# A change to a kernel

A Trainium2 kernel in raw Bass. Each change is traced through the code before it is run; then its result is given, and at the end why.

## The inputs

The reference program's inputs, by name, type and shape:

~~~text
x: float32 [32, 128, 128]
ctx_1024: float32 [32, 77, 128]
mask_1x1xSxS2_fk1: float32 [1, 1, 128, 77]
L0_attn_w_qkv: float32 [128, 3072]
L0_attn_w_gates: float32 [128, 16]
L0_attn_w_out: float32 [1024, 128]
L0_xattn_wq: float32 [128, 128]
L0_xattn_bq: float32 [128]
L0_xattn_wk: float32 [128, 128]
L0_xattn_bk: float32 [128]
L0_xattn_wv: float32 [128, 128]
L0_xattn_bv: float32 [128]
L0_xattn_wo: float32 [128, 128]
L0_xattn_bo: float32 [128]
L0_ffn_Wr: float32 [128, 8]
L0_ffn_W1: float32 [8, 128, 512]
L0_ffn_b1: float32 [8, 512]
L0_ffn_W2: float32 [8, 512, 128]
L0_ffn_b2: float32 [8, 128]
~~~

## The kernel

This version passes the check below. Parts that the changes do not touch are left out, as marked.

~~~python
from contextlib import ExitStack
import concourse.bass as bass
from concourse import mybir
ALU = mybir.AluOpType
ACT = mybir.ActivationFunctionType
AX = mybir.AxisListType
F32 = mybir.dt.float32
BF16 = mybir.dt.bfloat16
I32 = mybir.dt.int32
P = 128
B = 32
H, DH = 16, 64
INNER = H * DH
NCH = INNER // P
SOFTCAP = 50.0
S2 = 77
XD = P // H
NE, FF = 8, 512
NFC = FF // P
REGION = B * P + P
NT = 40
NBUF = 8
AHEAD = 3
ROW = P + 4
PROB, TOKEN = P, P + 1
NOBODY = 8000.0
EPS = 1e-5
HEAD_W = DH + 1
def head_of(wave, k):
    return 8 * (wave // 2) + 2 * k + wave % 2
class Chain:
    def __init__(self, eng, sem, per):
        self.eng, self.sem, self.per = eng, sem, per
    def start(self, batch):
        self.base, self.k = batch * self.per, 0
    def mark(self, ins):
        self.k += 1
        ins.then_inc(self.sem, 1)
    def need(self):
        self.eng.wait_ge(self.sem, self.base + self.k)
    def link(self, ins):
        self.mark(ins)
        self.need()
    def end(self):
        assert self.k == self.per, (self.k, self.per)
def at_least(eng, sem, value):
    if not isinstance(value, int) or value > 0:
        eng.wait_ge(sem, value)
def has(n, low, high):
    return not isinstance(n, int) or low <= n <= high
def run_steps(eng, step, early=lambda: None):
    step(-1, 1)
# ... lines 53 to 63 left out
def decoder_layer(nc, x, xT, ctxT, mask, w_qkv, w_gates, w_out, wq, bq, wk, bk, wv, bv, wo, bo,
                  Wr, W1, b1, W2, b2, out):
    out_rows = out.rearrange("b s d -> (b s) d")
    scratch = nc.dram_tensor("scratch", [NE * REGION + P, ROW], F32, kind="Internal").ap()
    with ExitStack() as ctx:
        def sb(name, shape, dt=F32):
            return ctx.enter_context(nc.sbuf_tensor(name, shape, dt))
        def sem(name):
            return ctx.enter_context(nc.semaphore(name))
        ps = ctx.enter_context(nc.psum_tensor("ps", [P, 8, 512], F32))
# ... lines 74 to 84 left out
        before = sb("before", [P, P])
# ... lines 86 to 115 left out
        k_exp = sb("k_exp", [P, 4, S2])
        v_exp = sb("v_exp", [S2, H, 32])
        logits = sb("logits", [P, H, S2])
        lowest = sb("lowest", [P, H])
        xsum = sb("xsum", [P, H])
        xrec = sb("xrec", [P, H])
        xprobsT = sb("xprobsT", [S2, H, P])
        xattnT = sb("xattnT", [P, P])
        row = [sb(f"row{u}", [P, ROW]) for u in range(2)]
        x2T = sb("x2T", [P, P])
# ... lines 126 to 170 left out
        pool_const, dve_const = sem("pool_const"), sem("dve_const")
        proj_ready, qk_kept, v_kept = sem("proj_ready"), sem("qk_kept"), sem("v_kept")
        scores_ready, tanh_done, exp_done, causal_done = (
            sem("scores_ready"), sem("tanh_done"), sem("exp_done"), sem("causal_done"))
# ... lines 175 to 177 left out
        gates_ready, gates_kept, gate_exp_done = sem("gates_ready"), sem("gates_kept"), sem("gate_exp_done")
# ... lines 179 to 184 left out
        xrec_done, xnorm_done = sem("xrec_done"), [sem(f"xnorm_done{k}") for k in range(2)]
        xpT_ready, xpT_kept, xpT3_kept = sem("xpT_ready"), sem("xpT_kept"), sem("xpT3_kept")
        xav_ready, xattnT_kept = sem("xav_ready"), sem("xattnT_kept")
        y2_ready, y2_kept = sem("y2_ready"), sem("y2_kept")
        x2T_ready, x2T_kept = sem("x2T_ready"), sem("x2T_kept")
# ... lines 190 to 206 left out
        N_FIRST, N_OTHER, N_FFN = 3, 10, 2
        N_POOL_CONST = 21
        N_DVE_CONST = 5
# ... lines 210 to 212 left out
        def _(sp):
            def load_batch(i, u):
                b = 2 * i + u
                if not (isinstance(b, int) and b < 2):
                    at_least(sp, gates_ready, b - 1)
                sp.dma_start(xT_sb[u][:], xT[:, bass.ds(b * P, P)]).then_inc(xT_loaded[u], 16)
                at_least(sp, qkv1_ready, b - 1)
                sp.dma_start(ctx_sb[u][:], ctxT[:, bass.ds(b * S2, S2)]).then_inc(ctx_loaded[u], 16)
                if not (isinstance(b, int) and b < 2):
                    at_least(sp, y_kept, b - 1)
                sp.dma_start(x_sb[u][:], x[bass.ds(b * P, P), :]).then_inc(x_loaded[u], 16)
# ... lines 224 to 260 left out
            def load_tile(jj, k):
                j = NBUF * jj + k
                start = sp.value_load(row_at[0:1, bass.ds(j, 1)], min_val=0, max_val=NE * REGION)
                at_least(sp, stats3_done, j + 1 - NBUF)
                sp.dma_start(trow[k][:], scratch[bass.ds(start, P), :]).then_inc(trow_loaded[k], 16)
# ... lines 266 to 273 left out
        def _(pool):
            def select(out_ap, in_ap, pattern, op, base=0, cm=0, fill=0.0):
                return pool.affine_select(out=out_ap, in_=in_ap, pattern=pattern, compare_op=op,
                                          fill=fill, base=base, channel_multiplier=cm)
            count = [0]
            def const(ins):
                ins.then_inc(pool_const, 1)
                count[0] += 1
            def settle():
                pool.wait_ge(pool_const, count[0])
            for t in (ones, ident, before, head_rows):
                const(pool.memset(t[:], 1.0))
            const(pool.memset(v_exp[:], 0.0))
            const(pool.memset(half_neg[:], -0.5))
            const(pool.iota(falling[:], [[-1, NE]], base=NE, channel_multiplier=0,
# ... lines 289 to 309 left out
            def take_wait():
                pool.sem_inc(pool_passed, 1)
            def step(i, u):
                n = 2 * i + u
                m, r = n - 1, n - 2
                def causal(g):
                    at_least(pool, exp_done, 4 * n + g + 1)
                    take_wait()
                    select(probs[g][:], probs[g][:], [[0, 4], [1, P]], ALU.is_ge, cm=-1).then_inc(causal_done, 1)
                if has(n, 1, B + 1):
                    a, z = (0 if has(n, 1, B) else 1), (2 if has(n, 2, B + 1) else 1)
                    if has(n, 1, B):
                        at_least(pool, stats1_done, m + 1)
# ... lines 323 to 355 left out
            def tile(jj, k):
                j = 4 * jj + k
                pool.wait_ge(stats3_done, j + 1)
                take_wait()
                pool.tensor_scalar(var3[:], mv3[k % 2][:, 1:2], EPS, None, ALU.add).then_inc(pool_3, 1)
                pool.wait_ge(pool_3, j + 1)
                take_wait()
                pool.tensor_tensor(rstd3[k % 2][:], var3[:], half_neg[:, 0:1], ALU.pow).then_inc(rstd3_done, 1)
                pool.wait_ge(x3_done, j + 1)
                take_wait()
                pool.indirect_dma_start(out_rows, bass.IndirectOffsetOnAxis(tok_i[k][:, 0:1], 0), x3[k][:], None,
                                        bounds_check=B * P - 1, oob_is_err=False).then_inc(out_written[k], 16)
# ... lines 368 to 371 left out
        def _(act):
            def step(i, u):
                n = 2 * i + u
                m, r = n - 1, n - 2
                def capped(g):
                    at_least(act, scores_ready, 4 * n + g + 1)
                    nc.scalar.activation(probs[g][:], ps[:, g % 2, :].rearrange("p (h i) -> p h i", h=4), ACT.Tanh,
                                         scale=1.0 / (DH ** 0.5 * SOFTCAP)).then_inc(tanh_done, 1)
                def exped(g):
                    act.wait_ge(tanh_done, 4 * n + g + 1)
                    nc.scalar.activation(probs[g][:], probs[g][:], ACT.Exp, scale=SOFTCAP).then_inc(exp_done, 1)
# ... lines 383 to 397 left out
                if has(n, 1, B):
                    at_least(act, lowest_done, m + 1)
                    for h in range(H // 2):
                        last = nc.scalar.activation(logits[:, h, :], logits[:, h, :], ACT.Exp,
                                                    bias=lowest[:, h:h + 1], scale=-1.0,
                                                    accum_out=xsum[:, h:h + 1])
                    last.then_inc(xexp_done, 1)
                if has(n, -1, B - 2):
                    for half in range(2):
                        at_least(act, proj_ready, 6 * (n + 1) + 5 + half)
                        nc.scalar.copy(v1[1 - u][:, 8 * half:8 * half + 8, 0:DH],
                                       ps[:, 6 + half, :].rearrange("p (h d) -> p h d", d=DH)).then_inc(v_kept, 1)
                if has(n, 0, B - 1):
                    for k in range(2):
                        at_least(act, attnT_ready, 2 * n + k + 1)
                        nc.scalar.copy(attnT[:, 4 * k:4 * k + 4, :],
                                       ps[:, k, :].rearrange("p (c i) -> p c i", c=4)).then_inc(attnT_kept, 1)
                if has(n, 1, B):
                    at_least(act, shifted, m + 1)
                    nc.scalar.activation(logits[:, H // 2:H, :], logits[:, H // 2:H, :], ACT.Exp,
                                         scale=-1.0).then_inc(xexp_done, 1)
                if has(n, 1, B):
                    for g in range(3):
                        at_least(act, xpT_ready, 4 * m + g + 1)
                        nc.scalar.copy(xprobsT[:, 4 * g:4 * g + 4, :],
                                       ps[0:S2, 2 + g, :].rearrange("p (h i) -> p h i", h=4)).then_inc(xpT_kept, 1)
            act.wait_ge(pool_const, N_POOL_CONST)
            run_steps(act, step)
            def gelu(j, k):
                act.wait_ge(hid_ready, j + 1)
                nc.scalar.activation(hid[k % 2][:], ps[:, 2 + k % 2, :], ACT.Gelu).then_inc(gelu_done, 1)
            def keep_hidT(j, k):
                act.wait_ge(hidT_ready, j + 1)
                nc.scalar.copy(hidT[k % 2][:], ps[:, 4 + k % 2, :].rearrange("p (c i) -> p c i", c=NFC)).then_inc(
                    hidT_kept, 1)
            gelu(0, 0)
            for j in range(1, AHEAD):
                gelu(j, j)
                keep_hidT(j - 1, j - 1)
            def tiles(jj):
                for k in range(NBUF):
                    j = NBUF * jj + k
                    if has(j, 0, NT - 1 - AHEAD):
                        gelu(j + AHEAD, k + AHEAD)
                    if has(j, 0, NT - AHEAD):
                        keep_hidT(j + AHEAD - 1, k + AHEAD - 1)
            with act.Fori(0, NT // NBUF - 1) as jj:
                tiles(jj)
            tiles(NT // NBUF - 1)
        @block.vector
        def _(dve):
            S, X, R = Chain(dve, dve_s, 7), Chain(dve, dve_x, 2), Chain(dve, dve_r, 10)
            T = Chain(dve, dve_t, 10 + 12)
            def step(i, u):
                n = 2 * i + u
                m, r = n - 1, n - 2
                has_s, has_x, has_r, has_p = (has(n, 0, B - 1), has(n, 1, B), has(n, 2, B + 1), has(n, -1, B - 2))
                S.start(n)
                X.start(m)
                R.start(r)
                def keep_qk(j):
                    if has_p:
                        at_least(dve, proj_ready, 6 * (n + 1) + j + 1)
                        bank, dst = (2, 3, 6, 7)[j], (qT, kT)[j // 2][1 - u]
                        dve.tensor_copy(dst[:, 4 * (j % 2):4 * (j % 2) + 4, :],
                                        ps[:, bank, :].rearrange("p (c t) -> p c t", c=4)).then_inc(qk_kept, 1)
                av_out = ps[:, 0:2, 0:4 * HEAD_W].rearrange("p g (k d) -> p g k d", d=HEAD_W)
                def over_sums(half):
                    at_least(dve, av_ready, 2 * n + half + 1)
                    S.mark(dve.reciprocal(rsum[:], av_out[:, :, :, DH]))
                def with_gates(half):
                    g = gate[:, 8 * half:8 * half + 8].rearrange("p (k g) -> p g k", g=2)
                    S.need()
                    S.mark(dve.tensor_tensor(rgate[:], rsum[:], g, ALU.mult))
                def normalise(half):
                    dst = attn[:, 512 * half:512 * half + 512].rearrange("p (k g d) -> p g k d", g=2, d=DH)
                    S.need()
                    dve.tensor_tensor(dst, av_out[:, :, :, 0:DH],
                                      rgate[:].unsqueeze(3).broadcast_to([P, 2, 4, DH]),
                                      ALU.mult).then_inc(attn_kept, 1)
                def masked(g):
                    at_least(dve, xscores_ready, 4 * m + g + 1)
                    dve.scalar_tensor_tensor(logits[:, 4 * g:4 * g + 4, :],
                                             ps[:, 2 + g, 0:4 * S2].rearrange("p (h k) -> p h k", h=4),
                                             -(XD ** -0.5), mask_sb[:].unsqueeze(1).broadcast_to([P, 4, S2]),
                                             ALU.mult, ALU.add).then_inc(xscores_kept, 1)
                def minimum(half):
                    heads = slice(8 * half, 8 * half + 8)
                    dve.wait_ge(xscores_kept, 4 * m + 2 * half + 2)
                    low = dve.tensor_reduce(lowest[:, heads], logits[:, heads, :], AX.X, ALU.min)
                    if half == 0:
                        low.then_inc(lowest_done, 1)
                    else:
                        X.mark(low)
                def shift():
                    heads = slice(H // 2, H)
                    X.need()
                    dve.tensor_tensor(logits[:, heads, :], logits[:, heads, :],
                                      lowest[:, heads].unsqueeze(2).broadcast_to([P, H // 2, S2]),
                                      ALU.subtract).then_inc(shifted, 1)
                def over_xsums(half):
                    heads = slice(8 * half, 8 * half + 8)
                    dve.wait_ge(xexp_done, 2 * m + half + 1)
                    if half == 1:
                        X.mark(dve.tensor_reduce(xsum[:, heads], logits[:, heads, :], AX.X, ALU.add))
                        X.need()
                    dve.reciprocal(xrec[:, heads], xsum[:, heads]).then_inc(xrec_done, 1)
                    if half == 1:
                        dve.wait_ge(xrec_done, 2 * m + 2)
                        dve.tensor_tensor(logits[:, heads, :], logits[:, heads, :],
                                          xrec[:, heads].unsqueeze(2).broadcast_to([P, H // 2, S2]),
                                          ALU.mult).then_inc(xnorm_done[1], 1)
                if has_r:
                    at_least(dve, y2_ready, r + 1)
                    dve.wait_ge(x1_bo_done, r + 1)
                    dve.tensor_tensor(y2[:], ps[:, 7, 0:P], x1_bo[:], ALU.add).then_inc(y2_kept, 1)
                    dve.wait_ge(y2_kept, r + 1)
                    R.link(dve.bn_stats(bn[:, 1, :], y2[:]))
                    dve.sem_inc(dve_passed, 1)
                    dve.bn_aggr(mv[:, 1, :], bn[:, 1, :]).then_inc(stats2_done, 1)
                keep_qk(0)
                if has(n, 1, B + 1):
                    at_least(dve, rstd_done, n)
                if has_x:
                    dve.tensor_scalar(x1[1 - u][:], y1[:], mv[:, 0, 0:1], rstd[:, 0:1], ALU.subtract,
                                      ALU.mult).then_inc(x1_done, 1)
                if has_r:
                    at_least(dve, scattered[u], 16 * (i - 1))
                    dve.tensor_scalar(row[u][:, 0:P], y2[:], mv[:, 1, 0:1], rstd[:, 1:2], ALU.subtract,
                                      ALU.mult).then_inc(x2_done, 1)
                keep_qk(1)
                if has_x:
                    at_least(dve, x1T_ready, m + 1)
                    dve.tensor_copy(x1T[:], ps[:, 4, 0:P]).then_inc(x1T_kept, 1)
                if has_r:
                    at_least(dve, x2T_ready, r + 1)
                    dve.tensor_copy(x2T[:], ps[:, 5, 0:P]).then_inc(x2T_kept, 1)
                keep_qk(2)
                if has_r:
                    at_least(dve, router_ready, r + 1)
                    lg = ps[:, 5, 0:NE]
                    R.mark(dve.tensor_reduce(r_max[:], lg, AX.X, ALU.max))
                if has_s:
                    at_least(dve, gate_exp_done, n + 1)
                    S.mark(dve.tensor_scalar(gate_1[:], gate_e[:], 1.0, None, ALU.add))
                if has_r:
                    R.need()
                    R.mark(dve.tensor_scalar(r_low[:], lg, r_max[:, 0:1], None, ALU.subtract))
                    R.mark(dve.scalar_tensor_tensor(r_key[:], lg, r_max[:, 0:1], falling[:], ALU.is_equal, ALU.mult))
                if has_s:
                    S.need()
                    S.mark(dve.reciprocal(gate[:], gate_1[:]))
                if has_r:
                    R.need()
                    R.mark(dve.tensor_reduce(r_first[:], r_key[:], AX.X, ALU.max))
                if has_x:
                    at_least(dve, qkv1_ready, m + 1)
                    dve.tensor_scalar(q1T[:], ps[:, 7, 0:P], bq_sb[:, 0:1], None, ALU.add)
                    dve.scalar_tensor_tensor(k_exp[:], ps[:, 7, P:P + S2].unsqueeze(1).broadcast_to([P, 4, S2]),
                                             bk_sb[:, 0:1], in_group[:].unsqueeze(2).broadcast_to([P, 4, S2]),
                                             ALU.add, ALU.mult)
                    dve.tensor_tensor(v_diag, ps[0:S2, 7, 2 * P:3 * P].rearrange("p (c h d) -> p c h d", c=4, h=4),
                                      bv_sb[:, :].rearrange("p (c h d) -> p c h d", c=4, h=4),
                                      ALU.add).then_inc(qkv1_kept, 1)
                if has_r:
                    R.need()
                    dve.tensor_scalar(one_hot_b[:], falling[:], r_first[:, 0:1], None, ALU.is_equal)
                    dve.tensor_scalar(one_hot[:], falling[:], r_first[:, 0:1], None,
                                      ALU.is_equal).then_inc(one_hot_done, 1)
                if has_s:
                    over_sums(0)
                    with_gates(0)
                    normalise(0)
                if has_r:
                    at_least(dve, place_ready, r + 1)
                    R.mark(dve.tensor_tensor(r_at[:], ps[:, 5, P:P + NE], placed[:], ALU.add))
                if has_x:
                    masked(0)
                if has_r:
                    R.need()
                    dve.tensor_tensor(placed[:], ps[:, 5, P + NE:P + 2 * NE], placed[:], ALU.add).then_inc(place_kept, 1)
                if has_r:
                    dve.wait_ge(one_hot_done, r + 1)
                    R.mark(dve.tensor_tensor(r_pos[:], r_at[:], one_hot[:], ALU.mult))
                if has_x:
                    masked(1)
                    minimum(0)
                    masked(2)
                keep_qk(3)
                if has_r:
                    R.need()
                    R.mark(dve.tensor_reduce(pos_f[:], r_pos[:], AX.X, ALU.add))
                if has_x:
                    masked(3)
                if has_r:
                    R.need()
                    R.mark(dve.tensor_copy(pos_i[u][:], pos_f[:]))
                if has_s:
                    over_sums(1)
                    with_gates(1)
                    normalise(1)
                if has_x:
                    minimum(1)
                    over_xsums(0)
                    shift()
                if isinstance(n, int) and n == B:
                    dve.wait_ge(place_kept, r + 1)
                    dve.tensor_copy(tail_i[:], placed[:]).then_inc(tail_done, 1)
                if has_r:
                    R.mark(dve.tensor_scalar(row[u][:, TOKEN:TOKEN + 1], row[u][:, TOKEN:TOKEN + 1], 2.0 * P, None,
                                             ALU.add))
                    dve.wait_ge(r_exp_done, r + 1)
                    R.need()
                    dve.reciprocal(row[u][:, PROB:PROB + 1], r_sum[:]).then_inc(row_done, 1)
                if has_x:
                    over_xsums(1)
                    at_least(dve, xpT_ready, 4 * m + 4)
                    dve.tensor_copy(xprobsT[:, 12:16, :],
                                    ps[0:S2, 5, :].rearrange("p (h i) -> p h i", h=4)).then_inc(xpT3_kept, 1)
                    X.end()
                if has_s:
                    at_least(dve, y_ready, n + 1)
                    dve.wait_ge(x_loaded[u], 16 * (i + 1))
                    dve.tensor_tensor(y1[:], ps[:, 0, 0:P], x_sb[u][:], ALU.add).then_inc(y_kept, 1)
                    dve.wait_ge(y_kept, n + 1)
                    S.link(dve.bn_stats(bn[:, 0, :], y1[:]))
                    dve.sem_inc(dve_passed, 1)
                    dve.bn_aggr(mv[:, 0, :], bn[:, 0, :]).then_inc(stats1_done, 1)
                    S.end()
                if has_x:
                    at_least(dve, xav_ready, m + 1)
                    dve.tensor_copy(xattnT[:], ps[:, 6, 0:P]).then_inc(xattnT_kept, 1)
                if has_p:
                    at_least(dve, gates_ready, n + 2)
                    dve.tensor_copy(gate_z[:], ps[:, 3, 0:H]).then_inc(gates_kept, 1)
                if has_r:
                    R.end()
            def split_biases():
                dve.wait_ge(b_loaded, 32)
                for w in range(2):
                    T.link(dve.tensor_copy(b_part[w][0][:], b_in[w][:]))
                    T.link(dve.tensor_tensor(b_rest[w][:], b_in[w][:], b_part[w][0][:], ALU.subtract))
                    T.link(dve.tensor_copy(b_part[w][1][:], b_rest[w][:]))
                    T.link(dve.tensor_tensor(b_rest[w][:], b_rest[w][:], b_part[w][1][:], ALU.subtract))
                    T.link(dve.tensor_copy(b_part[w][2][:], b_rest[w][:]))
                dve.memset(ones_3[:], 1.0).then_inc(b_split, 1)
            v_diag = bass.AP(v_exp[:].tensor, v_exp[:].offset, [list(v_exp[:].ap[0]), [P, 4], [32 + XD, 4], [1, XD]])
            dve.wait_ge(pool_const, N_POOL_CONST)
            dve.tensor_reduce(in_group[:], head_rows[:, :].rearrange("p (g k) -> p k g", g=4), AX.X,
                              ALU.add).then_inc(dve_const, 1)
            dve.wait_ge(other_w, 16 * N_OTHER)
            dve.tensor_scalar(mask_sb[:], mask_sb[:], 1.0e9, None, ALU.mult).then_inc(dve_const, 1)
            dve.tensor_copy(before_b[:], before[:]).then_inc(dve_const, 1)
            dve.tensor_copy(ones_b[:], ones[:]).then_inc(dve_const, 1)
            dve.tensor_copy(placed[:], region_of[:]).then_inc(dve_const, 1)
            dve.wait_ge(dve_const, N_DVE_CONST)
            T.start(0)
            run_steps(dve, step, split_biases)
            dve.wait_ge(place_kept, B)
            T.link(dve.tensor_tensor(n_rows[:], placed[:], region_of[:], ALU.subtract))
            T.link(dve.tensor_scalar(n_tiles_i[:], n_rows[:], P - 1.0, None, ALU.add))
            T.link(dve.tensor_scalar(n_tiles_i[:], n_tiles_i[:], P.bit_length() - 1, None, ALU.logical_shift_right))
            T.link(dve.tensor_copy(n_tiles[:], n_tiles_i[:]))
            T.link(dve.tensor_tensor_scan(tile_end[:], ones[:, 0:NE], n_tiles[:], 0.0, ALU.mult, ALU.add))
            def over_tiles(t):
                return t[0:1, :].unsqueeze(1).broadcast_to([1, NT + 1, NE])
            T.link(dve.tensor_tensor(past[:], tile_no[:], over_tiles(tile_end), ALU.is_ge))
            T.link(dve.tensor_reduce(t_exp[:], past[:], AX.X, ALU.add))
            T.link(dve.tensor_tensor(past[:], past[:], over_tiles(n_tiles), ALU.mult))
            T.link(dve.tensor_reduce(t_start[:], past[:], AX.X, ALU.add))
            T.link(dve.tensor_tensor(t_row[:], tile_no[:, :, 0], t_start[:], ALU.subtract))
            T.link(dve.tensor_scalar(t_start[:], t_exp[:], float(REGION), None, ALU.mult))
            T.link(dve.scalar_tensor_tensor(t_row[:], t_row[:], float(P), t_start[:], ALU.mult, ALU.add))
            dve.tensor_scalar(row_at[:], t_row[:], float(NE * REGION), None, ALU.min).then_inc(table_done, 1)
            dve.tensor_scalar(exp_at[:], t_exp[:], NE - 1.0, None, ALU.min).then_inc(table_done, 1)
            T.end()
            def keep_xeT(j, k):
                dve.wait_ge(xeT_ready, j + 1)
                dve.tensor_copy(xeT[k % 2][:], ps[:, k % 2, 0:P]).then_inc(xeT_kept, 1)
            def residual(j, k, use):
                dve.wait_ge(y3_ready, j + 1)
                at_least(dve, x3_done, j - 1)
                dve.scalar_tensor_tensor(y3[k % 2][:], ps[:, 6 + k % 2, 0:P], trow[k][:, PROB:PROB + 1],
                                         trow[k][:, 0:P], ALU.mult, ALU.add).then_inc(y3_kept, 1)
                at_least(dve, out_written[k % 4], 16 * use)
                dve.tensor_copy(tok_i[k % 4][:], trow[k][:, TOKEN:TOKEN + 1])
                dve.wait_ge(y3_kept, j + 1)
                dve.bn_stats(bn3[:], y3[k % 2][:]).then_inc(dve_3, 1)
                dve.wait_ge(dve_3, j + 1)
                dve.sem_inc(dve_passed, 1)
                dve.bn_aggr(mv3[k % 2][:], bn3[:]).then_inc(stats3_done, 1)
            def norm3(j, k):
                dve.wait_ge(rstd3_done, j + 1)
                dve.tensor_scalar(x3[k % 4][:], y3[k % 2][:], mv3[k % 2][:, 0:1], rstd3[k % 2][:, 0:1],
                                  ALU.subtract, ALU.mult).then_inc(x3_done, 1)
            def tiles(jj):
                for k in range(NBUF):
                    j = NBUF * jj + k
                    if has(j, 0, NT - 1 - AHEAD):
                        keep_xeT(j + AHEAD, k + AHEAD)
                    residual(j, k, 2 * jj + k // 4)
                    if has(j, 1, NT):
                        norm3(j - 1, k - 1)
            for j in range(AHEAD):
                keep_xeT(j, j)
            tiles(0)
            with dve.Fori(1, NT // NBUF - 1) as jj:
                tiles(jj)
            tiles(NT // NBUF - 1)
            norm3(NT - 1, NBUF - 1)
        @block.tensor
        def _(pe):
            mm, tr = pe.matmul, pe.transpose
            def step(i, u):
                n = 2 * i + u
                m, r = n - 1, n - 2
                has_s, has_x, has_r, has_p = (has(n, 0, B - 1), has(n, 1, B), has(n, 2, B + 1), has(n, -1, B - 2))
                def scores(g):
                    if g == 0:
                        at_least(pe, qk_kept, 4 * (n + 1))
                        at_least(pe, attnT_kept, 2 * n)
                        at_least(pe, y_kept, n)
                    else:
                        at_least(pe, tanh_done, 4 * n + 2)
                    for k in range(4):
                        for w in range(2):
                            h = head_of(g + w, k)
                            rows = slice(DH * (h % 2), DH * (h % 2) + DH)
                            last = mm(ps[:, w, k * P:(k + 1) * P], kT[u][rows, h // 2, :], qT[u][rows, h // 2, :],
                                      start=True, stop=True)
                            if k == 3:
                                last.then_inc(scores_ready, 1)
                def project(j, chunk=None):
                    if not has_p:
                        return
                    bank = (2, 3, 6, 7, 6, 7)[j]
                    xt = xT_sb[1 - u]
                    if j == 0:
                        pe.wait_ge(xT_loaded[1 - u], 16 * (i + u + 1))
                        at_least(pe, xpT_kept, 3 * (n - 2) + 1)
                    elif j == 1:
                        at_least(pe, gates_kept, n + 1)
                        at_least(pe, xpT_kept, 3 * (n - 2) + 2)
                    elif j == 4:
                        at_least(pe, qk_kept, 4 * (n + 1) + 3)
                    elif j == 5:
                        at_least(pe, qk_kept, 4 * (n + 1) + 4)
                    if j < 4:
                        for c in range(4) if chunk is None else (chunk,):
                            e = (j // 2) * INNER + (4 * (j % 2) + c) * P
                            last = mm(ps[:, bank, c * P:(c + 1) * P], wqkv_sb[:, e:e + P], xt[:], start=True, stop=True)
                    else:
                        e = 2 * INNER + 512 * (j - 4)
                        last = mm(ps[:, bank, :], xt[:], wqkv_sb[:, e:e + 512], start=True, stop=True)
                    if chunk is None or chunk == 3:
                        last.then_inc(proj_ready, 1)
                def weigh(half):
                    if half == 0:
                        at_least(pe, tanh_done, 4 * n + 4)
                        at_least(pe, v_kept, 2 * (n + 1))
                    else:
                        at_least(pe, attn_kept, 2 * n + 1)
                    for w in range(2):
                        g = 2 * half + w
                        at_least(pe, causal_done, 4 * n + g + 1)
                        for k in range(4):
                            last = mm(ps[:, w, k * HEAD_W:(k + 1) * HEAD_W], probs[g][:, k, :],
                                      v1[u][:, head_of(g, k), :], start=True, stop=True)
                    last.then_inc(av_ready, 1)
                def project_out(half):
                    at_least(pe, attnT_kept, 2 * n + half + 1)
                    for c in range(4 * half, 4 * half + 4):
                        last = mm(ps[:, 0, 0:P], attnT[:, c, :], wout_sb[:, c, :], start=(c == 0),
                                  stop=(c == NCH - 1))
                    if half:
                        last.then_inc(y_ready, 1)
                def transpose_probs(half):
                    at_least(pe, xnorm_done[half], m + 1)
                    for g in (2 * half, 2 * half + 1):
                        at_least(pe, xscores_kept, 4 * m + g + 1)
                        for k in range(4):
                            last = tr(ps[0:S2, 2 + g, k * P:(k + 1) * P], logits[:, 4 * g + k, :], ident[:])
                        last.then_inc(xpT_ready, 1)
                if has_s:
                    if isinstance(n, int) and n < 2:
                        pe.wait_ge(v_kept, 2 * (n + 1))
                    scores(0)
                if has_r:
                    at_least(pe, v_kept, 2 * min(n + 1, B))
                    at_least(pe, xattnT_kept, r + 1)
                    mm(ps[:, 7, 0:P], xattnT[:], wo_sb[:], start=True, stop=True).then_inc(y2_ready, 1)
                project(0)
                project(1)
                if has_s:
                    scores(2)
                if has_x:
                    at_least(pe, xpT_kept, 3 * (n - 2) + 3)
                    at_least(pe, x1_done, m + 1)
                    tr(ps[:, 4, 0:P], x1[1 - u][:], ident[:]).then_inc(x1T_ready, 1)
                if has_r:
                    at_least(pe, xpT3_kept, n - 1)
                    at_least(pe, x2_done, r + 1)
                    tr(ps[:, 5, 0:P], row[u][:, 0:P], ident[:]).then_inc(x2T_ready, 1)
                project(2)
                if has_r:
                    at_least(pe, x2T_kept, r + 1)
                    mm(ps[:, 5, 0:NE], x2T[:], wr_sb[:], start=True, stop=True).then_inc(router_ready, 1)
                if has_x:
                    at_least(pe, y2_kept, n - 1)
                    at_least(pe, x1T_kept, m + 1)
                    at_least(pe, ctx_loaded[1 - u], 16 * (i + u))
                    mm(ps[:, 7, 0:P], wq_sb[:], x1T[:], start=True, stop=True)
                    mm(ps[:, 7, P:P + S2], wk_sb[:], ctx_sb[1 - u][:], start=True, stop=True)
                    mm(ps[0:S2, 7, 2 * P:3 * P], ctx_sb[1 - u][:], wv_sb[:], start=True,
                       stop=True).then_inc(qkv1_ready, 1)
                if has_s:
                    weigh(0)
                if has_x:
                    at_least(pe, qkv1_kept, m + 1)
                for g in range(4):
                    if has_x:
                        if has_p and g < 2:
                            at_least(pe, qk_kept, 4 * (n + 1) + g + 1)
                        elif g == 0:
                            at_least(pe, xpT_kept, 3 * (n - 2) + 1)
                        elif g == 1:
                            at_least(pe, xpT_kept, 3 * (n - 2) + 2)
                            at_least(pe, gates_kept, B)
                        elif g == 3 and has_r:
                            at_least(pe, place_kept, r + 1)
                        rows = slice(32 * g, 32 * g + 32)
                        mm(ps[:, 2 + g, 0:4 * S2], q1T[rows, :], k_exp[rows, :, :].rearrange("p h k -> p (h k)"),
                           start=True, stop=True).then_inc(xscores_ready, 1)
                    project(3, g)
                    if has_r and g == 0:
                        at_least(pe, one_hot_done, r + 1)
                        mm(ps[:, 5, P:P + NE], before_b[:], one_hot_b[:], start=True, stop=True)
                        mm(ps[:, 5, P + NE:P + 2 * NE], ones_b[:], one_hot_b[:], start=True,
                           stop=True).then_inc(place_ready, 1)
                if has_s:
                    weigh(1)
                project(4)
                project(5)
                if has_s:
                    at_least(pe, attn_kept, 2 * n + 2)
                    for w in range(2):
                        for c in range(4):
                            last = tr(ps[:, w, c * P:(c + 1) * P], attn[:, (4 * w + c) * P:(4 * w + c + 1) * P],
                                      ident[:])
                        last.then_inc(attnT_ready, 1)
                if has_x:
                    transpose_probs(0)
                if has_s:
                    project_out(0)
                    project_out(1)
                if has_x:
                    transpose_probs(1)
                    at_least(pe, xpT_kept, 3 * (m + 1))
                    at_least(pe, xpT3_kept, m + 1)
                    if has_p:
                        at_least(pe, v_kept, 2 * (n + 1) + 1)
                    for k in range(4):
                        for c in range(4):
                            last = mm(ps[32 * c:32 * c + 32, 6, 0:P], v_exp[:, 4 * c + k, :],
                                      xprobsT[:, 4 * c + k, :], start=(k == 0), stop=(k == 3))
                    last.then_inc(xav_ready, 1)
                if has_p:
                    if not has_x:
                        at_least(pe, qk_kept, 4 * (n + 1) + 2)
                    mm(ps[:, 3, 0:H], xT_sb[1 - u][:], wg_sb[:], start=True, stop=True).then_inc(gates_ready, 1)
            pe.wait_ge(first_w, 16 * N_FIRST)
            pe.wait_ge(pool_const, N_POOL_CONST)
            pe.wait_ge(dve_const, N_DVE_CONST)
            pe.wait_ge(other_w, 16 * N_OTHER)
            run_steps(pe, step)
            def T(j, k, jj):
                pe.wait_ge(trow_loaded[k % NBUF], 16 * (jj + k // NBUF + 1))
                at_least(pe, xeT_kept, j - 1)
                tr(ps[:, k % 2, 0:P], trow[k % NBUF][:, 0:P], ident[:]).then_inc(xeT_ready, 1)
            def hidden(j, k, e):
                pe.wait_ge(xeT_kept, j + 1)
                at_least(pe, gelu_done, j - 1)
                mm(ps[:, 2 + k % 2, :], ones_3[:], b1_3[:, bass.ds(e * FF, FF)], start=True, stop=False)
                mm(ps[:, 2 + k % 2, :], xeT[k % 2][:], w1_sb[:, bass.ds(e * FF, FF)], start=False,
                   stop=True).then_inc(hid_ready, 1)
            def hidden_T(j, k):
                pe.wait_ge(gelu_done, j + 1)
                at_least(pe, hidT_kept, j - 1)
                for c in range(NFC):
                    last = tr(ps[:, 4 + k % 2, c * P:(c + 1) * P], hid[k % 2][:, c * P:(c + 1) * P], ident[:])
                last.then_inc(hidT_ready, 1)
            def output(j, k, e):
                pe.wait_ge(hidT_kept, j + 1)
                at_least(pe, y3_kept, j - 1)
                mm(ps[:, 6 + k % 2, 0:P], ones_3[:], b2_3[:, bass.ds(e * P, P)], start=True, stop=False)
                for c in range(NFC):
                    last = mm(ps[:, 6 + k % 2, 0:P], hidT[k % 2][:, c, :], w2_sb[:, bass.ds(e * FF + c * P, P)],
                              start=False, stop=(c == NFC - 1))
                last.then_inc(y3_ready, 1)
            def expert(j):
                return pe.value_load(exp_at[0:1, bass.ds(j, 1)], min_val=0, max_val=NE - 1)
            pe.wait_ge(ffn_w, 16 * N_FFN)
            pe.wait_ge(b_placed, 16 * 6)
            pe.wait_ge(table_done, 2)
            T(0, 0, 0)
            T(1, 1, 0)
            hidden(0, 0, expert(0))
            T(2, 2, 0)
            hidden(1, 1, expert(1))
            hidden_T(0, 0)
            hidden(2, 2, expert(2))
            hidden_T(1, 1)
            def tiles(jj):
                chosen = {0: expert(NBUF * jj)}
                for k in range(NBUF):
                    j = NBUF * jj + k
                    more = has(j, 0, NT - 1 - AHEAD)
                    if more:
                        T(j + AHEAD, k + AHEAD, jj)
                    output(j, k, chosen[k])
                    if more:
                        chosen[k + AHEAD] = expert(j + AHEAD)
                        hidden(j + AHEAD, k + AHEAD, chosen[k + AHEAD])
                    if k + 1 < AHEAD:
                        chosen[k + 1] = expert(j + 1)
                    if has(j, 0, NT - AHEAD):
                        hidden_T(j + AHEAD - 1, k + AHEAD - 1)
            tiles(0)
            with pe.Fori(1, NT // NBUF - 1) as jj:
                tiles(jj)
            tiles(NT // NBUF - 1)
_OUT = (B, P, P)
def kernel(x, ctx_1024, mask_1x1xSxS2_fk1, L0_attn_w_qkv, L0_attn_w_gates, L0_attn_w_out,
           L0_xattn_wq, L0_xattn_bq, L0_xattn_wk, L0_xattn_bk, L0_xattn_wv, L0_xattn_bv, L0_xattn_wo, L0_xattn_bo,
           L0_ffn_Wr, L0_ffn_W1, L0_ffn_b1, L0_ffn_W2, L0_ffn_b2):
    import numpy as np
    import concourse.bacc as bacc
    from concourse.bass_utils import run_bass_kernel_spmd
    x = np.asarray(x)
    ctx = np.asarray(ctx_1024)
    arrays = {
        "x": x.reshape(B * P, P),
        "xT": x.transpose(2, 0, 1).reshape(P, B * P),
        "ctxT": ctx.transpose(2, 0, 1).reshape(P, B * S2),
        "mask": np.asarray(mask_1x1xSxS2_fk1).reshape(P, S2),
        "w_qkv": L0_attn_w_qkv, "w_gates": L0_attn_w_gates, "w_out": L0_attn_w_out,
        "wq": L0_xattn_wq, "bq": np.asarray(L0_xattn_bq).reshape(P, 1),
        "wk": L0_xattn_wk, "bk": np.asarray(L0_xattn_bk).reshape(P, 1),
        "wv": L0_xattn_wv, "bv": L0_xattn_bv, "wo": L0_xattn_wo, "bo": L0_xattn_bo,
        "Wr": L0_ffn_Wr, "W1": L0_ffn_W1, "b1": L0_ffn_b1, "W2": L0_ffn_W2, "b2": L0_ffn_b2,
    }
    nc = bacc.Bacc("TRN2", target_bir_lowering=False, num_devices=1)
    args, ins = [], {}
    for name, a in arrays.items():
        a = np.ascontiguousarray(a)
        ins[f"in_{name}"] = a
        args.append(nc.dram_tensor(f"in_{name}", a.shape, mybir.dt.from_np(a.dtype), kind="ExternalInput").ap())
    out = nc.dram_tensor("out", _OUT, F32, kind="ExternalOutput").ap()
    decoder_layer(nc, *args, out)
    r = run_bass_kernel_spmd(nc, [ins], core_ids=[0])
    return r.results[0]["out"]
~~~

## The check

Each version is built for the chip and then run in the instruction-level simulator with its race detector on. The run must end, and the outputs must be finite and agree with the reference within bounds. A version can fail by a data race, a semaphore race, a deadlock, NaN or inf, wrong values, a read of memory that it has not written, or a refusal by the build. The simulator fills memory that was never written with NaN and refuses most reads of bytes that still belong to an earlier tile.

## Change 1, to the kernel above

~~~diff
--- before.py
+++ after.py
@@ -508,6 +508,10 @@
                                           xrec[:, heads].unsqueeze(2).broadcast_to([P, H // 2, S2]),
                                           ALU.mult).then_inc(xnorm_done[1], 1)
                 if has_r:
+                    at_least(dve, xav_ready, r + 1)
+                    dve.tensor_copy(xattnT[:], ps[:, 6, 0:P]).then_inc(xattnT_kept, 1)
+                keep_qk(0)
+                if has_r:
                     at_least(dve, y2_ready, r + 1)
                     dve.wait_ge(x1_bo_done, r + 1)
                     dve.tensor_tensor(y2[:], ps[:, 7, 0:P], x1_bo[:], ALU.add).then_inc(y2_kept, 1)
@@ -515,7 +519,7 @@
                     R.link(dve.bn_stats(bn[:, 1, :], y2[:]))
                     dve.sem_inc(dve_passed, 1)
                     dve.bn_aggr(mv[:, 1, :], bn[:, 1, :]).then_inc(stats2_done, 1)
-                keep_qk(0)
+                keep_qk(1)
                 if has(n, 1, B + 1):
                     at_least(dve, rstd_done, n)
                 if has_x:
@@ -525,7 +529,6 @@
                     at_least(dve, scattered[u], 16 * (i - 1))
                     dve.tensor_scalar(row[u][:, 0:P], y2[:], mv[:, 1, 0:1], rstd[:, 1:2], ALU.subtract,
                                       ALU.mult).then_inc(x2_done, 1)
-                keep_qk(1)
                 if has_x:
                     at_least(dve, x1T_ready, m + 1)
                     dve.tensor_copy(x1T[:], ps[:, 4, 0:P]).then_inc(x1T_kept, 1)
@@ -624,9 +627,6 @@
                     dve.sem_inc(dve_passed, 1)
                     dve.bn_aggr(mv[:, 0, :], bn[:, 0, :]).then_inc(stats1_done, 1)
                     S.end()
-                if has_x:
-                    at_least(dve, xav_ready, m + 1)
-                    dve.tensor_copy(xattnT[:], ps[:, 6, 0:P]).then_inc(xattnT_kept, 1)
                 if has_p:
                     at_least(dve, gates_ready, n + 2)
                     dve.tensor_copy(gate_z[:], ps[:, 3, 0:H]).then_inc(gates_kept, 1)
@@ -783,10 +783,18 @@
                         pe.wait_ge(v_kept, 2 * (n + 1))
                     scores(0)
                 if has_r:
+                    at_least(pe, xpT_kept, 3 * (r + 1))
+                    at_least(pe, xpT3_kept, r + 1)
                     at_least(pe, v_kept, 2 * min(n + 1, B))
+                    for k in range(4):
+                        for c in range(4):
+                            last = mm(ps[32 * c:32 * c + 32, 6, 0:P], v_exp[:, 4 * c + k, :],
+                                      xprobsT[:, 4 * c + k, :], start=(k == 0), stop=(k == 3))
+                    last.then_inc(xav_ready, 1)
+                project(0)
+                if has_r:
                     at_least(pe, xattnT_kept, r + 1)
                     mm(ps[:, 7, 0:P], xattnT[:], wo_sb[:], start=True, stop=True).then_inc(y2_ready, 1)
-                project(0)
                 project(1)
                 if has_s:
                     scores(2)
@@ -845,24 +853,18 @@
                             last = tr(ps[:, w, c * P:(c + 1) * P], attn[:, (4 * w + c) * P:(4 * w + c + 1) * P],
                                       ident[:])
                         last.then_inc(attnT_ready, 1)
+                if has_s:
+                    project_out(0)
                 if has_x:
                     transpose_probs(0)
                 if has_s:
-                    project_out(0)
                     project_out(1)
                 if has_x:
                     transpose_probs(1)
-                    at_least(pe, xpT_kept, 3 * (m + 1))
-                    at_least(pe, xpT3_kept, m + 1)
-                    if has_p:
-                        at_least(pe, v_kept, 2 * (n + 1) + 1)
-                    for k in range(4):
-                        for c in range(4):
-                            last = mm(ps[32 * c:32 * c + 32, 6, 0:P], v_exp[:, 4 * c + k, :],
-                                      xprobsT[:, 4 * c + k, :], start=(k == 0), stop=(k == 3))
-                    last.then_inc(xav_ready, 1)
                 if has_p:
-                    if not has_x:
+                    if has_x:
+                        at_least(pe, xpT_kept, 3 * m + 2)
+                    else:
                         at_least(pe, qk_kept, 4 * (n + 1) + 2)
                     mm(ps[:, 3, 0:H], xT_sb[1 - u][:], wg_sb[:], start=True, stop=True).then_inc(gates_ready, 1)
             pe.wait_ge(first_w, 16 * N_FIRST)
~~~

### Trace

1. Hunks in order.
- Vector, step start: `xattnT` copy (reads bank 6; `xav_ready`, `xattnT_kept`) and `keep_qk(0)` (bank 2) now stand before the y2 block.
- Vector: the old `keep_qk(0)` place becomes `keep_qk(1)` (bank 3), ahead of the `rstd_done` wait; the later `keep_qk(1)` is removed.
- Vector, step end: the old `xattnT` copy is removed.
- Tensor, step start: the 16 xav matmuls (bank 6, reading `v_exp`, `xprobsT`) now run under `has_r`, then `project(0)`, then the y2 matmul (bank 7).
- Tensor, step end: `project_out(0)` (bank 0) moves ahead of `transpose_probs(0)` (banks 2, 3); the old xav block with three waits goes; the gates matmul (bank 3) gains `xpT_kept >= 3*m+2`.

2. Indices of the moved xav. Formerly batch m ran at step m+1, now at m+2. Batch 0: step 2, r=0, waits `xpT_kept >= 3`, `xpT3_kept >= 1`. Batch 15: step 17, waits 48 and 16. Batch 31: step 33, waits 96 and 32. Scalar adds three per batch and Vector one, so each value means exactly that all four groups of the batch are in `xprobsT`. `has(n, 2, B + 1)` covers the same 32 batches as `has(n, 1, B)` one step earlier, giving 32 increments of `xav_ready`. `run_steps` is left out; the old y2 work already required those r steps.

3. Can `xprobsT` be overwritten before the delayed read? Scalar overwrites batch 0's groups with batch 1's at step 2, after `xpT_ready >= 5`. Tensor raises that in `transpose_probs(0)` of step 2, after the xav matmuls in its stream. The Trainium skill (TensorE) states that MATMULs start and complete in program order, and the increment sits on the transpose. Vector's slice 12:16 waits for `xpT_ready >= 8`, later still. The bytes remain batch 0's.

4. What of `v_exp`? Vector writes `v_diag` for batch 1 at step 2 behind `at_least(dve, qkv1_ready, m + 1)`, value 2. The qkv1 matmuls of step 2 follow the xav. Batch 0's `v_diag` was made visible by Tensor's `qkv1_kept >= 1` in step 1. Neither direction is open.

5. Bank 6, previous users. At step n, for steps 2 to 31, it last held `project(4)` of batch n, made in step n-1 and read by Scalar as V half 0. The removed wait was `2 * (n + 1) + 1` in old indexing, which in the new step is 2n+1. The retained `v_kept >= 2 * min(n + 1, B)` stands before the matmuls: step 2 demands 6, meaning both halves for batches 0 to 2. Step 32 and step 33 demand 64, all that exist. It covers bank 6 and also bank 7 for y2.

6. Bank 6, next user. `project(2)` overwrites it. Before it stands the y2 matmul behind `xattnT_kept >= r+1`, signalled by the copy that reads bank 6. `project(0)`, now in between, writes bank 2 only. Is the accumulation sound? Each `32*c` output lies in its own quadrant, opened by k=0 and closed by k=3, with nothing between them in bank 6.

7. `xattnT` in SBUF: Vector writes batch r after `xav_ready >= r+1`; the y2 matmul reading batch r-1 is ahead of that xav on Tensor. At step 3 the copy waits for 2, after step 2's y2 matmul. One buffer suffices.

8. Does the new start of a step deadlock? For step 2: Tensor `scores(0)` needs `qk_kept >= 12`, `attnT_kept >= 4`, `y_kept >= 2`, all produced in step 1. Xav needs counts 3, 1 and 6, also from step 1: Scalar's last three copies, Vector's group 3 copy, V copies. Vector then copies `xattnT`; Tensor runs `project(0)` (`xT_loaded`, `xpT_kept >= 1`); Vector does `keep_qk(0)`; Tensor meets `xattnT_kept >= 1` and issues y2. Vector's y2 block goes on. No Tensor wait here needs a Vector event placed later.

9. `keep_qk(1)` moved before `rstd_done`. It waits for `proj_ready >= 6*(n+1)+2`. `project(1)` needs `gates_kept >= n+1`: step -1 gives 1, step n-1 gives n+1, by `gate_z` at the step end. It needs `xpT_kept >= 3*(n-2)+2` as well, already exceeded. Stats2 is signalled before `keep_qk(1)`, so Pool's rstd work is not held up. Tensor reaches `x1_done` only after `scores(2)`, which asks Scalar for tanh of the first wave. That tanh depends on `scores(0)`. The exact Pool and Scalar lines in the gap are left out; the printed waits form no circle.

10. Does moving the copies reuse `qT` too early? `keep_qk(0)` and `keep_qk(1)` write `qT[1-u]` for batch n+1. Its readers were the scores of step n-1, before `project(0)` on Tensor, whose `proj_ready` gates the copy. Scores of step n read `qT[u]`. The count order 0,1,2,3 is intact.

11. Vector's y2 data: `y2_kept` and `R.link` are unchanged, and `x1_done` still follows the y2 read of the single `x1_bo`. The R chain still begins with the link and is not touched by the copies. Its total: link 1, r_max 2, r_low 3, r_key 4, r_first 5, r_at 6, r_pos 7, pos_f 8, pos_i 9, TOKEN 10, which matches `Chain(dve, dve_r, 10)`.

12. `project_out(0)` ahead of `transpose_probs(0)`. It waits for `attnT_kept >= 2*n+1`, so Scalar has finished reading bank 0; bank 1 is not written. Scalar's attnT copies precede its second exp and depend on `attnT_ready`, already issued. The bank 0 group stays open across transposes. Those go to banks 2 and 3; by the Trainium skill (PSUM) `first_mm` clears bits only in its own 2 KiB bank, so c=4..7 still accumulate. Vector's earlier reads of banks 0 and 1 were finished by `attn_kept >= 2*n+2`.

13. Gates matmul in bank 3. With xav gone, who orders Scalar's read of group 1 there? Batch m group 1 is the copy number 3m+2, exactly the new wait: 2 at step 1, 47 at m=15, 92 at step 31 (m=30). Step 0 and step -1 take the `else` branch, `qk_kept` 6 and 2, as `keep_qk(1)` of those steps. In `has_x` steps that read was already awaited at g=1.

14. The other removed order: after step n's end Tensor no longer knows groups 2 and 3 were read. `scores(0)` touches banks 0 and 1 only; the next xav then waits for all four. Bank 4 (`x1T`) and bank 5 (`x2T`) also keep `xpT_kept` and `xpT3_kept` waits of their own.

15. Vector step end: `gate_z` waits for `gates_ready >= n+2`, which needs no `xattnT_kept`. Tensor therefore cannot be stuck on the removed copy. SP loads use `gates_ready`, `qkv1_ready` and `y_kept`, with counts unaltered.

16. The tail. Step 33 performs xav and y2 for batch 31; `project(0)` returns at once. FFN use of bank 6 follows the `xattnT_kept` wait, and bank 7 follows `table_done`, behind Vector's last y2 read. Banks 2 and 3 follow `xpT_kept >= 96`.

17. Legality: all moved instructions keep their operands, PSUM columns and engines, and no SBUF is added. The symbolic waits use the same affine forms as before.

18. Weighing: the riskiest new access is the delayed xav read of `xprobsT` and its write into bank 6. `at_least(pe, xpT_kept, 3 * (r + 1))`, `at_least(pe, xpT3_kept, r + 1)` and the full `v_kept` wait close it, and Tensor order guards the overwrite. Bank 3 is closed by `3 * m + 2`. No printed fault remains; the remaining doubt is a cycle through omitted Pool or Scalar lines. The forecast is a pass.

Verdict before the run: it passes the check (chance of passing: 90 in 100).

### Result

The version passed the check.

## Why change 1 passed

A near version failed with a data race:

~~~text
PsumBankConflict: PSUM bank conflict (core 0): PE WRITE(ps) and the earlier Activation READ(ps) both use PSUM bank 3, partitions 0-31, and nothing orders them: the earlier instruction is Activation instruction #39 and engine PE is only synchronized with Activation instructions through #37.
Prior Instruction I-1011 : ACT TensorCopy wait:S[xpT_ready]>=2 out=[dt.float32@xprobsT_set+512:[[2048, 77], [1, 512]]] in=[dt.float32@ps_set+1536:[[4096, 77], [1, 512]]]  update:S[xpT_kept]++1
[cut]
~~~

From that version to this one:

~~~diff
--- before.py
+++ after.py
@@ -863,5 +863,7 @@
                     transpose_probs(1)
                 if has_p:
-                    if not has_x:
+                    if has_x:
+                        at_least(pe, xpT_kept, 3 * m + 2)
+                    else:
                         at_least(pe, qk_kept, 4 * (n + 1) + 2)
                     mm(ps[:, 3, 0:H], xT_sb[1 - u][:], wg_sb[:], start=True, stop=True).then_inc(gates_ready, 1)
~~~

The change could most easily have broken in bank 3 at the end of a step. `transpose_probs(0)` puts group 1 of batch m there, Scalar copies it to `xprobsT`, and the gates matmul then writes `ps[:, 3, 0:H]`. Before the change, Tensor had passed `at_least(pe, xpT_kept, 3 * (m + 1))` of the xav block by then. The change moves that block to the next step. `at_least(pe, xpT_kept, 3 * m + 2)` replaces the lost order: Scalar adds three per batch, so group 1 is increment 3m+2.

The near version lacks this wait. Its message shows an Activation read of bank 3 that waited for `xpT_ready` >= 2 and adds to `xpT_kept`: group 1 of batch 0, whose required count is 2. PE was synchronized with Activation only through #37, and the read is #39. The PE instruction is not named. It is likely the gates matmul of step 1, the instruction that the differing lines guard.

The rule comes from the message: two engines' uses of one bank and its partitions must be ordered. The PSUM page agrees and gives `PSUM_COLLISION` on the chip (not run).

The delayed xav is held by `3 * (r + 1)`, `r + 1` and the `v_kept` wait, and the overwrite of `xprobsT` by Tensor's program order.

The trace in hindsight. The forecast was right. Step 13 decided it: it asked who orders Scalar's read of group 1 once xav is gone, and closed it with the new wait, the one line the near version lacks. Steps 3 to 6 close the delayed xav.

Step 13 is false in "92 at step 31 (m=30)": `has_p` is `has(n, -1, B - 2)`, so the last gates matmul is at step 30, m=29, and waits for 89. The finding stands.

Steps 2 and 9 leaned in part on left-out lines (`run_steps`; Pool and Scalar). The pass settles step 9's and step 18's doubt about a cycle, for the simulator.

To carry over. When a block that carries semaphore waits moves to a later step, check each instruction that stays behind it for a PSUM bank order it got only from those waits, and count the exact increment it now needs.
